# A change to a kernel

A Trainium2 kernel in raw Bass. Each change is traced through the code before it is run; then its result is given, and at the end why.

## The kernel

This version passes the check below. Parts that the changes do not touch are left out, as marked.

~~~python
from contextlib import ExitStack
import concourse.bass as bass
from concourse import mybir
f32, bf16, i32, i16 = mybir.dt.float32, mybir.dt.bfloat16, mybir.dt.int32, mybir.dt.int16
ALU = mybir.AluOpType
ACT = mybir.ActivationFunctionType
AX = mybir.AxisListType
ENG = mybir.EngineType
P = 128
CH = 16
GR = 4
AR = 8
TABLES = 8
MASKED = 1.0e30
NOTHING = 1.0e29
LN_EPS = BN_EPS = 1e-5
def gnn_kernel(nc, x, src, dst, ea, ew, w0, b0, g0, be0, wq, bq, wk, bk, wv, bv, we, wskip, bskip,
               g1, be1, w2, b2, w3, wself, out):
    N, F = x.shape
    E = src.shape[0]
    ED = ea.shape[1]
    assert F == P
    W = (N + P - 1) // P
    NP = W * P
    T = (E + P - 1) // P
    assert T % GR == 0
    GN = T // GR + W - 1
    PB = (GN * GR + P - 1) // P
    PC = PB * P
    GQ = PC // GR
    NCH = PC // CH
    assert NCH % 2 == 0
    X1 = 1 + ED
    FX = F + X1
    XP = 3 * X1
    XX = 3 * XP
    SCALE = float(F) ** -0.5
    FAR = 1 << 13
    assert FAR >= NP + P
    FULL = N // P
    REST = N - FULL * P
    BLK = [(b, min(4, W - b)) for b in range(0, W, 4)]
    NB = len(BLK)
    QB = [(b, min(3, W - b)) for b in range(0, W, 3)]
    NQ = len(QB)
    assert N % 2 == 0
    FW = N // 2
    FP = T + FW - 1
    NBK = (FP + 63) // 64
    FB = NBK // 2
    assert FB * P == FP and FP == NBK * 64
    FA = (FW + P - 1) // P
    J = 2 * W
    HB = 16
    NPL = NBK // 4
    NPRE = NBK - NPL
    PRE_CH = NPRE * 4
    PRE_N = PRE_CH * 4
    ALL_CH = NBK * 4
    ALL_N = ALL_CH * 4
    AK = W + 2
    def dram(name, shape, dt):
        return nc.dram_tensor(name, shape, dt).ap()
    W1 = W + 1
    ROWS = P * W1
    def by_partition(t):
        return t.rearrange("(p w) f -> p w f", p=P)
    src_t, dst_all = dram("src_tiles", [PC, P], i32), dram("dst_tiles", [PC + 1, P], i32)
    dst_t = dst_all[0:PC, :]
    ew_t, ea_t = dram("weight_tiles", [PC, P], f32), dram("attr_tiles", [PC, P * ED], f32)
    ea_p = dram("attr_pairs", [PC, P * ED], f32)
    ea_x = dram("attr_parts", [GQ, XP, GR, P], bf16)
    q_d = dram("window_queries", [P, W, P], f32)
    x_d = dram("window_query_extras", [3, X1, NP], bf16)
    loc_p = dram("local_dst_pairs", [PC, P], bf16)
    win_d = dram("window_of_pair", [PC, 1], i16)
    table = dram("gather_table", [ROWS, F], f32)
    tile_rows = dram("tile_rows", [PC, 2 * P], i32)
    adj_d = dram("adjacency_blocks", [NBK, P, W * P], bf16)
    cols_d = dram("pair_columns", [P, 5, FP], bf16)
    turned_d = dram("turned_nodes_kept", [P, NP], f32)
    bw_d = dram("weighted_blocks", [NBK, 64, J, P], f32)
    sums_d = dram("attention_sums", [(W + AR) * P, FX], f32)
    agg_d = [dram(f"node_sums{l}", [AK * P, F], f32) for l in range(2)]
    ctx = ExitStack()
    with ctx:
        def sb(name, shape, dt=f32):
            return ctx.enter_context(nc.sbuf_tensor(name, shape, dt))
        def sem(name):
            return ctx.enter_context(nc.semaphore(name))
        X = sb("X", [P, W, F])
        NH = max(W * F, CH * FX + CH * P + GR * P + AR * FX)
        NR1 = max((3 * W * FX + 1) // 2, 5 * CH * P, 4 * PC, FB * 2 * P, (3 * W * P + 1) // 2, 2 * TABLES * 4 * P)
        hflat = sb("H", [P, NH])[:, :]
        H = hflat[:, 0:W * F].rearrange("p (w f) -> p w f", f=F)
        HT = sb("HT", [P, max(NP, 2 * P * ED + PC, 2 * PC, 3 * CH * P)])[:, :]
        accflat = sb("ACC", [P, max(W * FX, 2 * PC + FW + 1, 4 * PC, 3 * FP // 2)])[:, :]
        ACC = accflat[:, 0:W * FX].rearrange("p (w f) -> p w f", f=FX)
        r1 = sb("R1", [P, NR1])[:, :]
        R2 = sb("R2", [P, 2 * CH * P], f32)
        G = sb("G", [P, CH, FX])
# ... lines 102 to 127 left out
        WT = sb("WT", [P, 3, P])
        C = sb("C", [P, FX])
        VX = sb("VX", [P, X1])
        VXT = sb("VXT", [X1, P])
        xbias = sb("xbias", [X1, 1])
        r2b = R2[:, :].bitcast(bf16)
        def pairs(ap):
            return ap.rearrange("p (b e) -> p b e", e=P)
        rows_dst, rows_src = (pairs(accflat[:, k * PC:(k + 1) * PC]) for k in (2, 3))
        rows_locb = pairs(G[:, :, :].rearrange("p j f -> p (j f)")[:, 0:PC // 2].bitcast(bf16))
# ... lines 138 to 145 left out
        ea_parts = ea_flat.rearrange("p (a j e) -> p j a e", j=3, a=X1)
        assert at + XP * P // 2 <= NH
        rows_srcf = pairs(R2[:, 4 * P:4 * P + PC])
        prep = sb("prep", [P, 4 * PB + 3 * (W - 1)])
# ... lines 150 to 195 left out
        w_first = R2[:, at:at + NBK]
        assert at + NBK <= 2 * CH * P
        fine_rows = r1[:, 0:FB * 2 * P].rearrange("p (b k e) -> p b k e", k=2, e=P)
        fine_dst, fine_src = fine_rows[:, :, 0, :], fine_rows[:, :, 1, :]
# ... lines 200 to 208 left out
        hot_v = r2b[:, 2 * P * HB:2 * P * HB + 2 * J * HB].rearrange("p (u g j q) -> p u g j q", u=2, g=HB // 2, j=J)
        assert 2 * (P + J) * HB <= 4 * CH * P
        ramp = G[:, :, :].rearrange("p j f -> p (j f)").bitcast(bf16)[:, 0:2 * P].rearrange("p (j q) -> p j q", q=2)
        adj = htb[:, 0:2 * W * P].rearrange("p (u w c) -> p u w c", u=2, w=W)
# ... lines 213 to 217 left out
        QT = accflat[:, 0:NP]
        QK = QT.rearrange("p (w n) -> p w n", n=P)
# ... lines 220 to 222 left out
        GT = r1[:, at:at + 2 * GR * P].rearrange("p (u j e) -> p u j e", u=2, j=GR)
        at += 2 * GR * P
        GX = r1[0:XX, at:at + AR * GR * P // 2].bitcast(bf16).rearrange("p (u m) -> p u m", u=AR)
        at += AR * GR * P // 2
        masked = r1[:, at:at + 3 * GR * P].rearrange("p (k m) -> p k m", k=3)
        BEHIND = at + 3 * GR * P
        assert BEHIND <= NR1
        penalty = r2b[:, 2 * CH * P:4 * CH * P].rearrange("p (u j e) -> p u j e", u=2, j=CH)
        G_att = [G[:, :, :], hflat[:, 0:CH * FX].rearrange("p (j f) -> p j f", f=FX)]
# ... lines 232 to 234 left out
        ET = hflat[:, at:at + GR * P].rearrange("p (j n) -> p j n", n=P)
        at += GR * P
        sums = hflat[:, at:at + AR * FX].rearrange("p (j f) -> p j f", f=FX)
        assert at + AR * FX <= NH
        queries = R2[:, 0:AR * P].rearrange("p (j n) -> p j n", n=P)
        extras = [l2[0:XX, j * P // 2:(j + 1) * P // 2].bitcast(bf16) for j in range(AR)]
        winrow = R2[:, 0:PC // 2].bitcast(i16)
        EXT = r1[0:X1, 0:NP]
        FG = (FB + 3) // 4
# ... lines 244 to 246 left out
        w_rem = accflat[:, at:at + 4 * P]
        assert at + 4 * P <= accflat.shape[1] and PC + 6 * P <= cols_pc.shape[1]
        BW_load = [o[:, 0:NP] for o in (accflat, r1)]
        assert FP // 2 + J * HB // 2 <= cols_pc.shape[1] and 5 * J * HB <= 4 * CH * P
        hot_s2 = G[:, :, :].rearrange("p j f -> p (j f)")[:, 0:P * HB].bitcast(bf16).rearrange("p (u g j q) -> p u g j q", u=2, g=HB // 2, j=P)
        ramp2 = G[:, :, :].rearrange("p j f -> p (j f)")[:, P * HB:P * HB + P].bitcast(bf16).rearrange("p (j q) -> p j q", q=2)
# ... lines 253 to 266 left out
        at += 320
        assert at <= accflat.shape[1]
        staged = [HT[0:J, k * HB * P:(k + 1) * HB * P] for k in range(3)]
        staged2 = [hflat[0:J, k * HB * P:(k + 1) * HB * P] for k in range(3)]
        assert 3 * HB * P <= NP
        at = BEHIND
        hot_sa = r1[:, at:at + P * HB].bitcast(bf16).rearrange("p (u g j q) -> p u g j q", u=2, g=HB // 2, j=P)
        at += P * HB
        assert at <= NR1 and NP == W * F
        H3T = r1[:, 0:NP]
        AGT = hflat[:, 0:NP]
        unordered = sb("unordered", [P, 1], i32)
        psum = ctx.enter_context(nc.psum_tensor("psum", [P, 8, 512], f32))
        def bank4(b):
            return psum[:, b, :].rearrange("p (k f) -> p k f", f=P)
        def dep(s):
            return psum[:, s // 3, (s % 3) * FX:(s % 3 + 1) * FX]
        words_p = psum[:, 4, 0:320].rearrange("p (u k) -> p u k", u=2)
        columns_p = psum[:, 4, 0:320].bitcast(bf16).rearrange("p (u k q) -> p u k q", u=2, k=5)
# ... lines 286 to 392 left out
        s_wo = sem("weighted_one_hots_written")
        s_wb = sem("weighted_adjacency_built")
        s_we = sem("weighted_adjacency_copied")
        s_hx = [sem("weight_or_node_rows_gathered0"), sem("weight_or_node_rows_gathered1")]
        s_pc = [sem("pair_columns_loaded0"), sem("pair_columns_loaded1")]
        s_bst = [sem(f"weighted_pairs_stored{k}") for k in range(3)]
        s_tm = sem("sources_multiplied")
        s_ta = sem("sources_added")
        s_out = sem("output_stored")
        block = ctx.enter_context(nc.Block())
        TAIL = T * P - E
        assert 0 < TAIL and 0 < REST
        def fills(t, fill, m, end):
            for r0, r1_, c0 in [(T - 1, T, (P - TAIL) * m)] + [(r, min(r + P, end), 0) for r in range(T, end, P)]:
                for c in range(c0, P * m, P):
                    n = min(P, P * m - c)
                    yield t[r0:r1_, c:c + n], fill[0:r1_ - r0, 0:n]
        dst_fills = list(fills(dst_all, far[:, :], 1, PC + 1))
        src_ew_fills = list(fills(src_t, zeros[:, :].bitcast(i32), 1, PC)) + list(fills(ew_t, zeros[:, :], 1, PC))
        attr_fills = list(fills(ea_t, zeros[:, :], ED, PC))
        WEIGHTS = 16 * (7 + 1 + 9 + 3)
        DST_PADS, PADS, ATTR_PADS = 16 * (1 + len(dst_fills)), 16 * (2 + len(src_ew_fills)), 16 * (1 + len(attr_fills))
        def load_windows(eng, first, n):
            return nc.values_load_multi_w_load_instructions(
                win[0:1, bass.ds(first, n)], engines=[eng], min_val=0, max_val=W - 1,
                skip_runtime_bounds_check_because="a count of at most W - 1 boundaries")[1]
        def load_flag(eng):
            return nc.values_load_multi_w_load_instructions(
                unordered[0:1, 0:1], engines=[eng], min_val=0, max_val=P,
                skip_runtime_bounds_check_because="a count of partitions")[1][0]
        assert PC % CH == 0 and GN >= 2 * AR
        def slot(p):
            return G_att[p // CH % 2][:, p % CH, :]
        def load_places(first, n):
            return nc.values_load_multi_w_load_instructions(
                put[0:1, bass.ds(first, n)], engines=[ENG.SP], min_val=0, max_val=W + AR - 1,
                skip_runtime_bounds_check_because="a window's number, or one of the places after them")[1]
        COLS_READY = 16 * (2 + FG)
        STEPS = GN + 5
        assert 2 * STEPS - 5 >= PRE_N
        LATE = NPL * 16
        SENDS = NB * (NPRE - 2)
        def builds_until(n):
            return PRE_N + min(LATE, (LATE * n + SENDS - 1) // SENDS)
        def builds_after(n):
            return range(builds_until(n), builds_until(n + 1))
        def one_hots_at(q):
            return 4 * (q - PRE_CH) * SENDS // LATE - 9
        def one_hots_before(n):
            return [(q, k) for q in range(PRE_CH, ALL_CH) for k in range(5) if one_hots_at(q) + 2 * k == n]
        @block.sync
        def _(sp):
            sp.dma_start(dst_t.rearrange("r e -> (r e)")[0:E], dst).then_inc(s_padd, 16)
            sp.wait_ge(s_const, 1)
            for part, value in dst_fills:
                sp.dma_start(part, value).then_inc(s_padd, 16)
            sp.wait_ge(s_padd, DST_PADS)
            linear = dst_all.rearrange("r e -> (r e)")
            for o, flat in ((dst_l, linear[0:PC * P]), (next_l, linear[1:PC * P + 1])):
                sp.dma_start(o, flat.rearrange("(p c) -> p c", p=P)).then_inc(s_lin, 16)
            sp.dma_start(tile_end[:, :].unsqueeze(2), ends_of_tiles, allow_slow_non_contiguous=True).then_inc(s_tdst, 16)
            sp.dma_start(src_t.rearrange("r e -> (r e)")[0:E], src).then_inc(s_pad, 16)
            sp.dma_start(ew_t.rearrange("r e -> (r e)")[0:E], ew).then_inc(s_pad, 16)
            for part, value in src_ew_fills:
                sp.dma_start(part, value).then_inc(s_pad, 16)
            sp.dma_start(X[:, 0:FULL, :], x[0:FULL * P, :].rearrange("(w p) f -> p w f", p=P)).then_inc(s_x, 16)
            sp.dma_start(X[0:REST, FULL, :], x[FULL * P:N, :]).then_inc(s_x, 16)
            sp.wait_ge(s_order, 1)
            sp.wait_ge(s_pad, PADS)
            sp.dma_start(tile_rows[:, 0:P], dst_t).then_inc(s_pad, 16)
            sp.dma_start(tile_rows[:, P:2 * P], src_t).then_inc(s_pad, 16)
            sp.wait_ge(s_toff, 2)
            sp.dma_start(win_d.rearrange("(b p) a -> p b a", p=P), wofi[:, :].unsqueeze(2),
                         allow_slow_non_contiguous=True).then_inc(s_pw, 16)
            sp.wait_ge(s_loc, 1)
            sp.dma_start(loc_p.rearrange("(b p) e -> p b e", p=P), rows_locb).then_inc(s_pw, 16)
            sp.wait_ge(s_pw, 32)
            sp.wait_ge(s_srcf, 1)
            sp.wait_ge(s_ftv, FG)
# ... lines 472 to 502 left out
            for u in range(2):
                sp.wait_ge(s_eaw[u], 16 * len(range(u, PB, 2)))
            def load_rows(c):
                if c >= 2:
                    sp.wait_ge(s_mem, c - 1)
                rows = loc_p[c * CH:(c + 1) * CH, :].rearrange("(a j) e -> a (j e)", a=1)
                sp.dma_start(locrow[:, c % 2, :], rows.broadcast_to([P, CH * P])).then_inc(s_lr[c % 2], 16)
            def load_attrs(m):
                if m >= 4:
                    sp.wait_ge(s_use, 2 * m - 6)
                h = m % 2 * CH // 2
                sp.dma_start(G_att[m // 2 % 2][:, h:h + CH // 2, F + 1:FX],
                             ea_p[m * CH // 2:(m + 1) * CH // 2, :].rearrange("j (e a) -> e j a", a=ED)).then_inc(s_ea[m % 4], 16)
            def load_queries(k):
                if k >= AR:
                    sp.wait_ge(s_row, k - AR + 1)
                number = numbers[k % GR]
                sp.dma_start(queries[:, k % AR, :], q_d[:, bass.ds(number, 1), :].rearrange("p a c -> p (a c)")).then_inc(s_qw[k % AR], 16)
                extra = x_d.rearrange("i a (w n) -> (i a) w n", n=P)[:, bass.ds(number, 1), :].broadcast_to([XP, 3, P])
                sp.dma_start(extras[k % AR], extra).then_inc(s_qw[k % AR], 16)
                parts = ea_x[k].rearrange("r j e -> r (j e)").unsqueeze(0).broadcast_to([3, XP, GR * P])
                sp.dma_start(GX[:, k % AR, :], parts).then_inc(s_qw[k % AR], 16)
            def put_sums(k):
                sp.wait_ge(s_acc, k + 1)
                sp.dma_start(sums_d.rearrange("(w n) f -> n w f", n=P)[:, bass.ds(places[k % GR], 1), :].rearrange("n a f -> n (a f)"),
                             sums[:, k % AR, :]).then_inc(s_fl[k % AR], 16)
            sp.wait_ge(s_trc, 2 * NB)
            sp.dma_start(turned_d, HT[:, 0:NP]).then_inc(s_x, 16)
            for b, (w0_, n) in enumerate(BLK):
                sp.wait_ge(s_qh, 2 * b + 2)
                sp.dma_start(q_d[:, w0_:w0_ + n, :], QK[:, w0_:w0_ + n, :]).then_inc(s_qd, 16)
                sp.wait_ge(s_qx, 2 * b + 2)
                sp.dma_start(x_d[:, :, w0_ * P:(w0_ + n) * P].rearrange("i a m -> a i m"), QX3[:, :, w0_ * P:(w0_ + n) * P]).then_inc(s_qd, 16)
            sp.wait_ge(s_att, 1)
            for c in range(2):
                load_rows(c)
            for m in range(4):
                load_attrs(m)
            sp.wait_ge(s_qd, 32 * NB)
            def load_columns(i):
                o = columns_a if i < NPRE else columns2
                if i not in (0, 1, NPRE, NPRE + 1):
                    sp.wait_ge(s_wo, 4 * i - 4)
                sp.dma_start(o[:, i % 2], cols_d[:, :, 64 * i:64 * i + 64]).then_inc(s_pc[i % 2], 16)
            def store_pairs(c):
                sp.wait_ge(s_we, 4 * c + 4)
                o = staged2[c % 3]
                sp.dma_start(bw_d[c // 4][HB * (c % 4):HB * (c % 4 + 1)].rearrange("q m c -> m q c"),
                             o.rearrange("m (q c) -> m q c", c=P)).then_inc(s_bst[c % 3], 16)
            for i in range(2):
                load_columns(i)
            sp.wait_ge(s_axw, 16 * GR * PB)
            AHEAD = 8
            for k in range(STEPS + AHEAD):
                if k < GN:
                    if k % GR == 0:
                        numbers = load_windows(ENG.SP, k, GR)
                    load_queries(k)
                g = k - AHEAD
                if k % 8 == 6 and 2 <= (k + 2) // 8 < NPRE:
                    load_columns((k + 2) // 8)
                if g in range(GN):
                    if g % GR == 0:
                        places = load_places(g, GR)
                    put_sums(g)
                    if g % 4 == 0 and (g // 4 + 2) * GR < GN:
                        load_rows(g // 4 + 2)
                    if g % 2 == 1 and 2 * (g // 2 + 4) < GN:
                        load_attrs(g // 2 + 4)
            for k in range(AR):
                sp.wait_ge(s_fl[k], 16 * len(range(k, GN, AR)))
            sp.wait_ge(s_wb, PRE_N)
            for k in range(3):
                sp.wait_ge(s_bst[k], 16 * len(range(k, PRE_CH, 3)))
            for c in range(4):
                w0_, w1_ = 4 * (NB * c // 4), min(W, 4 * (NB * (c + 1) // 4))
                sp.dma_start(ACC[:, w0_:w1_, :], sums_d[w0_ * P:w1_ * P, :].rearrange("(w n) f -> n w f", n=P)).then_inc(s_ea[c], 16)
            sp.wait_ge(s_acc, GN)
            sp.dma_start(HT[:, 0:NP], turned_d).then_inc(s_x, 16)
            for i in (NPRE, NPRE + 1):
                load_columns(i)
            def load_block(i):
                if i >= 2:
                    sp.wait_ge(s_tm, NB * (i - 1))
                if i >= NPRE:
                    for k in range(3):
                        sp.wait_ge(s_bst[k], 16 * len(range(k, 4 * i + 4, 3)))
                sp.dma_start(BW_load[i % 2], bw_d[i].rearrange("q (d w) c -> (q d) (w c)", d=2)).then_inc(s_al[i % 2], 16)
            sp.wait_ge(s_trc, 4 * NB)
            load_block(0)
            sp.wait_ge(s_mo, 2 * NB)
            load_block(1)
            sp.wait_ge(s_h, 3)
            sp.dma_start(by_partition(table)[:, 0:W, :], H).then_inc(s_tab, 16)
            stored, wanted = PRE_CH, NPRE + 2
            for i in range(2, NBK):
                load_block(i)
                while stored < ALL_CH and 4 * stored + 4 <= builds_until(NB * (i - 1)):
                    store_pairs(stored)
                    stored += 1
                while wanted < NBK and one_hots_at(4 * wanted) <= NB * (i + 2):
                    load_columns(wanted)
                    wanted += 1
            assert stored == ALL_CH and wanted == NBK
            sp.wait_ge(s_h, 4)
            for u in range(2):
# ... lines 609 to 669 left out
            def gather_attrs(k):
                if k == 0:
                    pool.wait_ge(s_pade, ATTR_PADS)
                    pool.wait_ge(s_hsplit, 1)
                if k >= 2:
                    pool.wait_ge(s_eaw[k % 2], 16 * (k // 2))
                    pool.wait_ge(s_arl, 2 * k - 3)
                tile = bass.IndirectOffsetOnAxis(ap=toff[:, k:k + 1], axis=0)
                pool.indirect_dma_start(out=rows_ea[:, k % 2, :], out_offset=None, in_=ea_t, in_offset=tile).then_inc(s_eag[k % 2], 16)
            def gather_weights(r):
                g = r // 4
                if g >= 2:
                    pool.wait_ge(s_ft, 2 * FG + g - 1)
                tile = bass.IndirectOffsetOnAxis(ap=toff_f[:, r:r + 1], axis=0)
                pool.indirect_dma_start(out=ew_rows[:, g % 2, r % 4, :], out_offset=None, in_=ew_t, in_offset=tile).then_inc(s_hx[g % 2], 16)
            def add_nodes(l):
                for b in range(NBK):
                    first = pool.value_load(node0[0:1, b:b + 1], min_val=0, max_val=2 * FW - 2)
                    pool.wait_ge(s_me, l * NBK + b + 1)
                    if l * NBK + b > 0:
                        pool.wait_ge(s_pd, 16 * (l * NBK + b))
                    pool.dma_start(agg_d[l][bass.ds(first, P), :], node_s[:, b % 2, :], accum_op=ALU.add).then_inc(s_pd, 16)
                    if l == 0 and b % 4 == 3 and b // 4 < PB:
                        gather_attrs(b // 4)
                    if l == 0 and b < FB:
                        gather_weights(b)
# ... lines 696 to 714 left out
        def _(v):
            steps = [0]
            def step(ins):
                steps[0] += 1
                ins.then_inc(s_d, 1)
                v.wait_ge(s_d, steps[0])
            def tt(o, a, b, op):
                return v.tensor_tensor(o, a, b, op)
            def ts(o, a, s1, s2, op0, op1=ALU.bypass):
                return v.tensor_scalar(o, a, s1, s2, op0, op1)
            def reduce(o, a, op=ALU.add):
                return v.tensor_reduce(out=o, in_=a, op=op, axis=AX.X)
            v.wait_ge(s_iota, 2)
            step(v.tensor_copy(iota[:, :], iota_i[:, :]))
# ... lines 729 to 764 left out
            def placing(done, base, k, m):
                n = [0]
                def do(ins):
                    n[0] += 1
                    ins.then_inc(done, 1)
                    v.wait_ge(done, base + k * m + n[0])
                return do
            with v.If(load_flag(ENG.DVE) > 0):
                do = placing(s_vp, 0, 0, 0)
# ... lines 774 to 883 left out
            PG = (PB + 3) // 4
# ... lines 885 to 934 left out
            def pair_one_hots(q):
                u, at = q % 2, slice(q * HB, (q + 1) * HB)
                if q >= 2:
                    v.wait_ge(s_bm, 2 * q - 2)
                twos = "p (g q) -> p g q"
                tt(hot_s[:, u], sl_c[:, at].rearrange(twos, q=2).unsqueeze(2).broadcast_to([P, HB // 2, P, 2]),
                   ramp.unsqueeze(1).broadcast_to([P, HB // 2, P, 2]), ALU.is_equal)
                tt(hot_v[:, u], val_c[:, at].rearrange(twos, q=2).unsqueeze(2).broadcast_to([P, HB // 2, J, 2]),
                   ramp[:, 0:J, :].unsqueeze(1).broadcast_to([P, HB // 2, J, 2]), ALU.is_equal).then_inc(s_o1, 1)
            def add_parts(l, b):
                n = l * NBK + b
                v.wait_ge(s_ag, n + 1)
                if n >= 2:
                    v.wait_ge(s_mg, n - 1)
                ts(merge_s[:, b % 2, :], iota[:, :], mcol[:, b:b + 1], None, ALU.is_equal)
                reduce(sum_s[:, b % 2, :], psum[:, 4 + b % 2, 0:3 * F].rearrange("p (k f) -> p f k", k=3)).then_inc(s_zr, 1)
# ... lines 951 to 961 left out
            def attr_rest(k):
                v.wait_ge(s_ahm, 2 * k + 1)
                tt(ea_rem, rows_ea[:, k % 2, :].rearrange("p (e a) -> p a e", a=ED), ea_parts[:, 0, 1:X1, :], ALU.subtract).then_inc(s_arl, 1)
            def attr_low(k):
                v.wait_ge(s_ahm, 2 * k + 2)
                tt(ea_parts[:, 2, 1:X1, :], ea_rem, ea_parts[:, 1, 1:X1, :], ALU.subtract).then_inc(s_arl, 1)
            def weight_parts(g):
                n = min(4, FB - 4 * g) * P
                v.wait_ge(s_fts, FG + g + 1)
                tt(w_rem[:, 0:n], psum[:, 7, 0:n], w_parts[:, 0, 0:n], ALU.subtract).then_inc(s_ftv, 1)
                v.wait_ge(s_ftv, FG + 2 * g + 1)
                step(v.tensor_copy(w_parts[:, 1, 0:n], w_rem[:, 0:n]))
                tt(w_parts[:, 2, 0:n], w_rem[:, 0:n], w_parts[:, 1, 0:n], ALU.subtract).then_inc(s_ftv, 1)
# ... lines 975 to 992 left out
            def batch_norm(l, use, gamma, beta):
# ... lines 994 to 1008 left out
                for b, (w0_, n) in enumerate(BLK):
                    v.wait_ge(s_bt, l * NB + b + 1)
                    full = n if w0_ + n < W else n - 1
                    if full:
                        o = X[:, w0_:w0_ + full, :]
# ... lines 1014 to 1020 left out
            for u in range(2):
                v.wait_ge(s_eaw[u], 16 * len(range(u, PB, 2)))
            v.wait_ge(s_axw, 16 * GR * PB)
            layer_norm(1)
# ... lines 1025 to 1059 left out
            def mask_rows(c):
                v.wait_ge(s_lr[c % 2], 16 * (c // 2 + 1))
                ts(penalty[:, c % 2], pairs(locrow[:, c % 2, :]), row[:, 0:1], MASKED, ALU.not_equal, ALU.mult).then_inc(s_mem, 1)
            def hot_step(q, k):
                i = q // 4
                beside = q < PRE_CH
                u, at = q % 2, slice(q % 4 * HB, (q % 4 + 1) * HB)
                columns = (columns_p if beside else columns2)[:, i % 2, :, at]
                hs = (hot_sa if beside else hot_s2)[:, u]
                hv = hot_va if beside else hot_v2
                hw = (hot_wa if beside else hot_w)[u]
                rp = ramp_a if beside else ramp2
                twos = "p (g q) -> p g q"
                if k == 0:
                    if q % 4 == 0:
                        v.wait_ge(s_pc[i % 2], 16 * (i // 2 + 1))
                        if beside:
                            step(ts(words_p[:, i % 2].bitcast(i32), words_a[:, i % 2], 0, None, ALU.logical_shift_right))
                    if q >= 2:
                        v.wait_ge(s_wb, 4 * q - 4)
                    tt(hs, columns[:, 1].rearrange(twos, q=2).unsqueeze(2).broadcast_to([P, HB // 2, P, 2]),
                       rp.unsqueeze(1).broadcast_to([P, HB // 2, P, 2]), ALU.is_equal)
                elif k == 1:
                    if q >= 1:
                        v.wait_ge(s_wo, q)
                    tt(hv, columns[:, 0].rearrange(twos, q=2).unsqueeze(2).broadcast_to([P, HB // 2, J, 2]),
                       rp[:, 0:J, :].unsqueeze(1).broadcast_to([P, HB // 2, J, 2]), ALU.is_equal).then_inc(s_hv, 1)
                else:
                    if k == 2:
                        v.wait_ge(s_hv, q + 1)
                    ins = tt(hw[k - 2], hv, columns[:, k].rearrange(twos, q=2).unsqueeze(2).broadcast_to([P, HB // 2, J, 2]), ALU.mult)
                    if k == 4:
                        ins.then_inc(s_wo, 1)
            v.wait_ge(s_qd, 32 * NB)
            step(v.tensor_copy(ramp_a, iota[:, :].unsqueeze(2).broadcast_to([P, P, 2])))
            mask_rows(0)
            for k in range(GN + 5):
                p, q = k - 1, k - 4
                if p in range(GN):
                    if p:
                        v.wait_ge(s_min, p)
                    tt(oldm[:, p % CH:p % CH + 1], newm[:, (p - 1) % CH:(p - 1) % CH + 1], anew[:, p:p + 1], ALU.max).then_inc(s_nmo, 1)
                if q in range(GN):
                    v.wait_ge(s_use, q + 1)
                    v.wait_ge(s_c, q + 1)
                    if q:
                        v.wait_ge(s_acc, q)
                    if q >= AR:
                        v.wait_ge(s_fl[q % AR], 16 * (q // AR))
                    v.scalar_tensor_tensor(sums[:, q % AR, :], sums[:, (q - 1) % AR, :], corr[:, q % CH:q % CH + 1],
                                           psum[:, 6, 0:FX], ALU.mult, ALU.add).then_inc(s_acc, 1)
                if p in range(GN):
                    v.wait_ge(s_row, p + 1)
                    if p >= 3:
                        v.wait_ge(s_et, p - 2)
                    if p * GR % CH == 0:
                        v.wait_ge(s_mem, p * GR // CH + 1)
                    v.wait_ge(s_nmo, p + 1)
                    at = p * GR % CH
                    v.tensor_tensor_reduce(out=masked[:, p % 3, :], in0=psum[:, 3, :],
                                           in1=penalty[:, p * GR // CH % 2, at:at + GR, :].rearrange("p j e -> p (j e)"),
                                           scale=1.0, scalar=oldm[:, p % CH:p % CH + 1],
                                           op0=ALU.add, op1=ALU.min, accum_out=newm[:, p % CH:p % CH + 1]).then_inc(s_min, 1)
                    if k % 4 == 2 and (k // 4 + 1) * CH < GN * GR:
                        mask_rows(k // 4 + 1)
                    v.wait_ge(s_min, p + 1)
                    ts(dif[:, p % CH:p % CH + 1], newm[:, p % CH:p % CH + 1], oldm[:, p % CH:p % CH + 1], stay[:, p:p + 1],
                       ALU.subtract, ALU.min).then_inc(s_dif, 1)
                if k < 2 * PRE_CH:
                    for j in range(2) if k % 2 == 0 else range(2, 5):
                        hot_step(k // 2, j)
            v.wait_ge(s_acc, GN)
            den = lns[:, 0, :]
            for b, (w0_, n) in enumerate(BLK):
                c = next(c for c in range(4) if b < NB * (c + 1) // 4)
                if b == NB * c // 4:
                    at = slice(w0_, min(W, 4 * (NB * (c + 1) // 4)))
                    v.wait_ge(s_ea[c], 16 * len(range(c, (GN + 1) // 2, 4)) + 16)
                    step(ts(den[:, at], ACC[:, at, F], 1.0e-37, None, ALU.max))
                    step(v.reciprocal(den[:, at], den[:, at]))
                o = ACC[:, w0_:w0_ + n, :]
                tt(o, o, den[:, w0_:w0_ + n].unsqueeze(2).broadcast_to([P, n, FX]), ALU.mult).then_inc(s_agn, 1)
            v.wait_ge(s_agn, NB)
            batch_norm(1, 1, cols[:, 5:6], cols[:, 6:7])
            layer_norm(2)
            v.sem_inc(s_h, 1)
            step(v.tensor_copy(ramp2, iota[:, :].unsqueeze(2).broadcast_to([P, P, 2])))
            def add_sources(n):
                w0_, k = BLK[n % NB]
                o = HT[:, w0_ * P:(w0_ + k) * P]
                v.wait_ge(s_tm, n + 1)
                if n < NB:
                    v.tensor_copy(o, psum[:, 5 + n % 3, 0:k * P]).then_inc(s_ta, 1)
                else:
                    v.wait_ge(s_ta, n - NB + 1)
                    tt(o, o, psum[:, 5 + n % 3, 0:k * P], ALU.add).then_inc(s_ta, 1)
            for n in range(-9, NB * NBK):
                for q, k in one_hots_before(n):
                    hot_step(q, k)
                if n >= 0:
                    add_sources(n)
            def add_blocks(use):
                for b, (w0_, n) in enumerate(BLK):
                    v.wait_ge(s_mo, use * NB + b + 1)
                    o = X[:, w0_:w0_ + n, :]
                    tt(o, o, bank4(2 + b % 2)[:, 0:n, :], ALU.add).then_inc(s_moc, 1)
                v.wait_ge(s_moc, (use + 1) * NB)
            add_blocks(2)
            layer_norm(3)
            v.sem_inc(s_h, 1)
# ... lines 1170 to 1180 left out
        def _(t):
            def mm(o, lhs_t, rhs, start=True, stop=True):
                return nc.tensor.matmul(o, lhs_t, rhs, start=start, stop=stop)
            t.wait_ge(s_w, WEIGHTS)
            t.wait_ge(s_const, 1)
# ... lines 1186 to 1221 left out
            PG = (PB + 3) // 4
            def to_columns(a, rows):
                for g in range(PG):
                    n = min(4, PB - 4 * g)
                    for j in range(n):
                        last_ins = nc.tensor.transpose(bank4(g)[:, j, :], rows[:, 4 * g + j, :], ident[:, :])
                    last_ins.then_inc(s_pt, 1)
            assert PG <= 4
            t.wait_ge(s_fval, 1)
            for g in range((FB + 3) // 4):
# ... lines 1232 to 1252 left out
            def build(b, u):
                n = 8 * b + u
                if u % 2 == 0:
                    t.wait_ge(s_o1, n // 2 + 1)
                if n >= 2:
                    t.wait_ge(s_ev, n - 1)
                for k in range(8):
                    q = 8 * (u % 2) + k
                    last_ins = mm(psum[:, 2 * (u % 2) + k // 4, k % 4 * P:k % 4 * P + J],
                                  hot_s[:, n // 2 % 2, q // 2, :, q % 2], hot_v[:, n // 2 % 2, q // 2, :, q % 2])
                last_ins.then_inc(s_bm, 1)
            def aggregate(l, b, block, windows):
                for w in windows:
                    last_ins = mm(psum[:, 4 + b % 2, 0:3 * F], block[:, w, :], H3[:, w, :, :].rearrange("p k f -> p (k f)"),
                                  start=w == 0, stop=w == W - 1)
                if w == W - 1:
                    last_ins.then_inc(s_ag, 1)
            def merge(l, b):
                n = l * NBK + b
                t.wait_ge(s_zr, n + 1)
                if l == 0 and n >= 1:
                    t.wait_ge(s_me, n)
                if l == 1:
                    t.wait_ge(s_me, n - 1)
                mm(psum[:, 6 + b % 2 * l, 0:F], merge_s[:, b % 2, :], sum_s[:, b % 2, :]).then_inc(s_mg, 1)
            def transposes(use, view, given=None, rows=P):
                t.wait_ge(s_trc, use * NB)
                for b, (w0_, n) in enumerate(BLK):
                    if given is not None:
                        t.wait_ge(given, b + 1)
                    if b >= 2:
                        t.wait_ge(s_trc, use * NB + b - 1)
                    for j in range(n):
                        last_ins = nc.tensor.transpose(bank4(b % 2)[0:rows, j, :], view(w0_ + j), ident[:, :])
                    last_ins.then_inc(s_tr, 1)
            def products(use, emit):
                t.wait_ge(s_moc, use * NB)
                for b, (w0_, n) in enumerate(BLK):
                    if b >= 2:
                        t.wait_ge(s_moc, use * NB + b - 1)
                    emit(2 + b % 2, w0_, n).then_inc(s_mo, 1)
            def transposes_back(l):
                t.wait_ge(s_bn, l + 1)
                for b, (w0_, n) in enumerate(BLK):
                    if b >= 2:
                        t.wait_ge(s_btc, l * NB + b - 1)
                    for j in range(n):
                        w = w0_ + j
                        m = min(P, N - w * P)
                        last_ins = nc.tensor.transpose(bank4(4 + b % 2)[0:m, j, :], HT[:, w * P:w * P + m], ident[:, :])
                    last_ins.then_inc(s_bt, 1)
            def turn_weights(g):
                n = min(4, FB - 4 * g)
                t.wait_ge(s_hx[g % 2], 16 * sum(min(4, FB - 4 * h) for h in range(g % 2, g + 1, 2)))
                if g >= 1:
                    t.wait_ge(s_ftv, FG + 2 * g - 1)
                for j in range(n):
                    last_ins = nc.tensor.transpose(bank4(7)[:, j, :], ew_rows[:, g % 2, j, :], ident[:, :])
                last_ins.then_inc(s_ft, 1)
# ... lines 1312 to 1337 left out
                    t.wait_ge(s_qx, 2 * b - 3)
                    t.wait_ge(s_qh, 2 * b - 2)
                mm(psum[:, 4 + b % 2, 0:n * P], C[:, 0:F], HT[:, w0_ * P:(w0_ + n) * P])
                mm(psum[0:X1, 6 + b % 2, 0:n * P], C[:, F:FX], HT[:, w0_ * P:(w0_ + n) * P]).then_inc(s_q, 1)
            t.wait_ge(s_qx, 2 * NB)
            t.wait_ge(s_qh, 2 * NB)
            t.wait_ge(s_att, 1)
            def build_weighted(n):
                beside = n < PRE_N
                q, i = n // 4, n % 4
                hs, hw = (hot_sa, hot_wa) if beside else (hot_s2, hot_w)
                bank = (1, 2, 7)[n % 3] if beside else n % 3
                if i == 0:
                    t.wait_ge(s_wo, q + 1)
                if n >= 3:
                    t.wait_ge(s_we, n - 2)
                for k in range(4):
                    r = 4 * i + k
                    for part in range(3):
                        last_ins = mm(bank4(bank)[0:J, k, :], hw[q % 2][part][:, r // 2, :, r % 2],
                                      hs[:, q % 2, r // 2, :, r % 2], start=part == 0, stop=part == 2)
                last_ins.then_inc(s_wb, 1)
            for k in range(STEPS):
                if k - 4 in range(GN):
                    t.wait_ge(s_etc, k - 3)
                    if k % 2 == 0:
                        t.wait_ge(s_ea[(k - 4) // 2 % 4], 16 * ((k - 4) // 8 + 1))
                    if k >= 5:
                        t.wait_ge(s_acc, k - 4)
                    for j in range(GR):
                        last_ins = mm(psum[:, 6, 0:FX], ET[:, j, :], slot(GR * (k - 4) + j), start=j == 0, stop=j == GR - 1)
                    last_ins.then_inc(s_use, 1)
                if k - 3 in range(GN):
                    t.wait_ge(s_exp, k - 2)
                    if k >= 4:
                        t.wait_ge(s_etc, k - 3)
                    for j in range(GR):
                        last_ins = nc.tensor.transpose(bank4(5)[:, j, :], masked[:, (k - 3) % 3, j * P:(j + 1) * P], ident[:, :])
                    last_ins.then_inc(s_et, 1)
                if 2 * k - 5 in range(PRE_N):
                    build_weighted(2 * k - 5)
                if k - 1 in range(GN):
                    t.wait_ge(s_gt, k)
                    if k >= 2:
                        t.wait_ge(s_min, k - 1)
                    t.wait_ge(s_qw[(k - 1) % AR], 48 * ((k - 1) // AR + 1))
                    o = psum[:, 3, :]
                    mm(o, extras[(k - 1) % AR], GX[:, (k - 1) % AR, :], stop=False)
                    last_ins = mm(o, queries[:, (k - 1) % AR, :], GT[:, (k - 1) % 2, :, :].rearrange("p j e -> p (j e)"), start=False)
                    last_ins.then_inc(s_row, 1)
                if k in range(GN):
                    t.wait_ge(s_g[k % 8], 64 * (k // 8 + 1))
                    if k >= 1:
                        t.wait_ge(s_gt, k)
                    for j in range(GR):
                        last_ins = nc.tensor.transpose(bank4(0)[:, j, :], slot(GR * k + j)[:, 0:F], ident[:, :])
                    last_ins.then_inc(s_t, 1)
                if 2 * k - 4 in range(PRE_N):
                    build_weighted(2 * k - 4)
            transposes(2, lambda w: ACC[:, w, 0:F], s_agn)
            transposes(3, lambda w: ACC[:, w, F:FX], rows=X1)
            t.wait_ge(s_trc, 4 * NB)
            def attention_out(bank, w, n):
                nodes = slice(w * P, (w + n) * P)
                o = psum[:, bank, 0:n * P]
                mm(o, WT[:, 0, :], AGT[:, nodes], stop=False)
                mm(o, VXT[:, :], EXT[:, nodes], start=False, stop=False)
                return mm(o, WT[:, 1, :], HT[:, nodes], start=False)
            t.wait_ge(s_x, 64)
            products(1, attention_out)
            transposes_back(1)
            t.wait_ge(s_h, 3)
            t.wait_ge(s_btc, 2 * NB)
            def send(n):
                w0_, k = BLK[n % NB]
                b = n // NB
                if n % NB == 0:
                    t.wait_ge(s_hx[b % 2], 16 * sum(min(4, FB - 4 * h) for h in range(b % 2, FG, 2)) + 16 * (b // 2 + 1))
                    t.wait_ge(s_al[b % 2], 16 * (b // 2 + 1))
                if n >= 3:
                    t.wait_ge(s_ta, n - 2)
                mm(psum[:, 5 + n % 3, 0:k * P], h_node[:, b % 2, :], BW_load[b % 2][:, w0_ * P:(w0_ + k) * P]).then_inc(s_tm, 1)
            for n in range(NB * NBK):
                send(n)
                for m in builds_after(n):
                    build_weighted(m)
            t.wait_ge(s_ta, NB * NBK)
            def scattered_out(bank, w, n):
                for j in range(n):
                    o = bank4(bank)[:, j, :]
                    mm(o, HT[:, (w + j) * P:(w + j + 1) * P], WT[:, 2, :], stop=False)
                    ins = mm(o, ones[0:1, :], b2row[:, :], start=False)
                return ins
            products(2, scattered_out)
            t.wait_ge(s_hsplit, 2)
            for b in range(NBK + 1):
                if b < NBK:
                    t.wait_ge(s_al[b % 3], 16 * (NBK // 2 * (b % 3 < 2) + b // 3 + 1))
# ... lines 1436 to 1446 left out
            def plain_out(bank, w, n):
                for j in range(n):
                    o = bank4(bank)[:, j, :]
                    mm(o, HT[:, (w + j) * P:(w + j + 1) * P], Wm[:, 5, :], stop=False)
                    ins = mm(o, H3T[:, (w + j) * P:(w + j + 1) * P], Wm[:, 6, :], start=False)
                return ins
            products(3, plain_out)
        @block.scalar
        def _(act):
            def activation(o, a, f, **kw):
                return nc.scalar.activation(o, a, f, **kw)
            for k, m in enumerate((w0, wq, wv, wskip, w2, w3, wself)):
                act.dma_start(Wm[:, k, :], m).then_inc(s_w, 16)
# ... lines 1460 to 1483 left out
            def layer_norm(l):
                act.wait_ge(s_lnc, l + 1)
                activation(HT[:, 0:NP], hflat[:, 0:NP], ACT.Square).then_inc(s_lnq, 1)
                act.wait_ge(s_lnv, l + 1)
                activation(lns[:, 2, :], lns[:, 1, :], ACT.Sqrt).then_inc(s_lns, 1)
# ... lines 1489 to 1495 left out
            def copy_nodes(l, b):
                n = l * NBK + b
                act.wait_ge(s_mg, n + 1)
                if n >= 2:
                    act.wait_ge(s_pd, 16 * (n - 1))
                activation(node_s[:, b % 2, :], psum[:, 6 + b % 2 * l, 0:F], ACT.Copy).then_inc(s_me, 1)
            def attr_high(k):
                act.wait_ge(s_eag[k % 2], 16 * (k // 2 + 1))
                if k >= 1:
                    act.wait_ge(s_axw, 16 * GR * k)
                activation(ea_parts[:, 0, 1:X1, :], rows_ea[:, k % 2, :].rearrange("p (e a) -> p a e", a=ED), ACT.Copy).then_inc(s_ahm, 1)
            def attr_middle(k):
                act.wait_ge(s_arl, 2 * k + 1)
                activation(ea_parts[:, 1, 1:X1, :], ea_rem, ACT.Copy).then_inc(s_ahm, 1)
            def weights_high(g):
                n = min(4, FB - 4 * g) * P
                act.wait_ge(s_ft, 2 * FG + g + 1)
                if g >= 1:
                    act.wait_ge(s_vs, 16 * (2 + g))
                activation(w_parts[:, 0, 0:n], psum[:, 7, 0:n], ACT.Copy).then_inc(s_fts, 1)
# ... lines 1516 to 1537 left out
            def copy_blocks(use, o, rows=P):
                for b, (w0_, n) in enumerate(BLK):
                    act.wait_ge(s_tr, use * NB + b + 1)
                    activation(o[:, w0_ * P:(w0_ + n) * P], psum[0:rows, b % 2, 0:n * P], ACT.Copy).then_inc(s_trc, 1)
            def sum_products(use, o, func, bias):
                for b, (w0_, n) in enumerate(BLK):
                    end = min((w0_ + n) * P, N)
                    act.wait_ge(s_mo, use * NB + b + 1)
                    activation(o[:, w0_ * P:end], psum[:, 2 + b % 2, 0:end - w0_ * P], func, bias=bias,
                               accum_out=bsum[:, b:b + 1]).then_inc(s_moc, 1)
            def batch_norm(l, func, scratch):
                act.wait_ge(s_bnc, l + 1)
                activation(scratch[:, 0:N], HT[:, 0:N], ACT.Square, bias=bns[:, 1:2], accum_out=bns[:, 2:3]).then_inc(s_bnq, 1)
                act.wait_ge(s_bnv, l + 1)
                activation(bns[:, 3:4], bns[:, 3:4], ACT.Sqrt).then_inc(s_bns, 1)
                act.wait_ge(s_bna, l + 1)
                activation(HT[:, 0:N], HT[:, 0:N], func, bias=bns[:, 5:6], scale=bns[:, 4:5]).then_inc(s_bn, 1)
            copy_blocks(0, HT)
            sum_products(0, HT, ACT.Identity, cols[:, 0:1])
            for u in range(2):
                act.wait_ge(s_eaw[u], 16 * len(range(u, PB, 2)))
            act.wait_ge(s_axw, 16 * GR * PB)
            batch_norm(0, ACT.Relu, hflat)
            layer_norm(1)
            copy_blocks(1, HT)
            for b, (w0_, n) in enumerate(BLK):
                act.wait_ge(s_q, b + 1)
                activation(QX3[:, 0, w0_ * P:(w0_ + n) * P], psum[0:X1, 6 + b % 2, 0:n * P], ACT.Identity,
                           bias=xbias[:, 0:1]).then_inc(s_qh, 1)
                activation(QT[:, w0_ * P:(w0_ + n) * P], psum[:, 4 + b % 2, 0:n * P], ACT.Identity,
                           bias=cols[:, 7:8]).then_inc(s_qh, 1)
            act.wait_ge(s_att, 1)
            act.wait_ge(s_qd, 32 * NB)
            oldm, newm, dif, corr = (att[:, k, :] for k in range(4))
            def copy_weighted(n):
                act.wait_ge(s_wb, n + 1)
                if n == 0:
                    act.wait_ge(s_x, 48)
                c, i = n // 4, n % 4
                if i == 0 and c >= 3:
                    act.wait_ge(s_bst[c % 3], 16 * (c // 3))
                o = (staged if n < PRE_N else staged2)[c % 3]
                activation(o[:, i * 4 * P:(i + 1) * 4 * P], psum[0:J, (1, 2, 7)[n % 3] if n < PRE_N else n % 3, :], ACT.Copy).then_inc(s_we, 1)
            def store_pairs_beside(c):
                act.wait_ge(s_we, 4 * c + 4)
                act.dma_start(bw_d[c // 4][HB * (c % 4):HB * (c % 4 + 1)].rearrange("q m c -> m q c"),
                              staged[c % 3].rearrange("m (q c) -> m q c", c=P)).then_inc(s_bst[c % 3], 16)
            for k in range(STEPS):
                if k - 3 in range(GN):
                    act.wait_ge(s_et, k - 2)
                    if k >= 4:
                        act.wait_ge(s_use, k - 3)
                    activation(ET, bank4(5), ACT.Copy).then_inc(s_etc, 1)
                if k % 2 == 1 and (k - 5) // 2 in range(PRE_CH):
                    store_pairs_beside((k - 5) // 2)
                if k - 2 in range(GN):
                    p = k - 2
                    act.wait_ge(s_min, p + 1)
                    e = masked[:, p % 3, :]
                    activation(e, e, ACT.Exp, bias=newm[:, p % CH:p % CH + 1], scale=-1.0).then_inc(s_exp, 1)
                    act.wait_ge(s_dif, p + 1)
                    activation(corr[:, p % CH:p % CH + 1], dif[:, p % CH:p % CH + 1], ACT.Exp).then_inc(s_c, 1)
                for n in (2 * k - 6, 2 * k - 5):
                    if n in range(PRE_N):
                        copy_weighted(n)
                if k in range(GN):
                    act.wait_ge(s_t, k + 1)
                    if k >= 2:
                        act.wait_ge(s_row, k - 1)
                    activation(GT[:, k % 2], bank4(0), ACT.Copy).then_inc(s_gt, 1)
            for k in range(3):
                act.wait_ge(s_bst[k], 16 * len(range(k, PRE_CH, 3)))
            copy_blocks(2, AGT)
            copy_blocks(3, EXT, rows=X1)
            sum_products(1, HT, ACT.Relu, cols[:, 4:5])
            batch_norm(1, ACT.Identity, AGT)
            layer_norm(2)
            act.wait_ge(s_h, 3)
            act.wait_ge(s_tab, 48)
            for m in range(PRE_N, ALL_N):
                copy_weighted(m)
            layer_norm(3)
            act.wait_ge(s_h, 4)
            activation(H3[:, :, 0, :], H, ACT.Copy).then_inc(s_hhi, 1)
            for b in range(NBK):
                copy_nodes(1, b)
            copy_blocks(4, HT)
            copy_blocks(5, H3T)
_INS = ["x", "src", "dst", "edge_attr_10", "edge_weight", "L0_gnn_weight", "L0_gnn_bias", "L0_gnn_gamma",
        "L0_gnn_beta", "L1_gnn_Wq", "L1_gnn_bq", "L1_gnn_Wk", "L1_gnn_bk", "L1_gnn_Wv", "L1_gnn_bv",
        "L1_gnn_We", "L1_gnn_Wskip", "L1_gnn_bskip", "L1_gnn_gamma", "L1_gnn_beta", "L2_gnn_W",
        "L2_gnn_b", "L3_gnn_W", "L3_gnn_W_self"]
def kernel(**inputs):
    import numpy as _np
    import concourse.bacc as _bacc
    from concourse import mybir as _mybir
    from concourse.bass_utils import run_bass_kernel_spmd as _run
    nc = _bacc.Bacc("TRN2", target_bir_lowering=False, num_devices=1)
    arrays, args = {}, []
    for name in _INS:
        a = _np.ascontiguousarray(inputs[name])
        arrays[f"in_{name}_dram"] = a
        args.append(nc.dram_tensor(f"in_{name}_dram", a.shape, _mybir.dt.from_np(a.dtype), kind="ExternalInput").ap())
    shape = inputs["x"].shape
    args.append(nc.dram_tensor("out_0_dram", shape, _mybir.dt.float32, kind="ExternalOutput").ap())
    gnn_kernel(nc, *args)
    r = _run(nc, [arrays], core_ids=[0])
    return r.results[0]["out_0_dram"]
~~~

## The check

Each version is built for the chip and then run in the instruction-level simulator with its race detector on. The run must end, and the outputs must be finite and agree with the reference within bounds. A version can fail by a data race, a semaphore race, a deadlock, NaN or inf, wrong values, a read of memory that it has not written, or a refusal by the build. The simulator fills memory that was never written with NaN and refuses most reads of bytes that still belong to an earlier tile.

## Change 1, to the kernel above

~~~diff
--- before.py
+++ after.py
@@ -52,7 +52,7 @@
     FA = (FW + P - 1) // P
     J = 2 * W
     HB = 16
-    NPL = NBK // 4
+    NPL = (NBK + 11) // 12 // 2 * 2
     NPRE = NBK - NPL
     PRE_CH = NPRE * 4
     PRE_N = PRE_CH * 4
@@ -429,7 +429,10 @@
                 skip_runtime_bounds_check_because="a window's number, or one of the places after them")[1]
         COLS_READY = 16 * (2 + FG)
         STEPS = GN + 5
-        assert 2 * STEPS - 5 >= PRE_N
+        ROUNDS = 2 * PRE_CH + 5
+        assert ROUNDS >= STEPS
+        def rounds_of(k):
+            return range(k * ROUNDS // STEPS, (k + 1) * ROUNDS // STEPS) if k < STEPS else range(0)
         LATE = NPL * 16
         SENDS = NB * (NPRE - 2)
         def builds_until(n):
@@ -559,8 +562,9 @@
                         numbers = load_windows(ENG.SP, k, GR)
                     load_queries(k)
                 g = k - AHEAD
-                if k % 8 == 6 and 2 <= (k + 2) // 8 < NPRE:
-                    load_columns((k + 2) // 8)
+                for v in rounds_of(k):
+                    if v % 8 == 6 and 2 <= (v + 2) // 8 < NPRE:
+                        load_columns((v + 2) // 8)
                 if g in range(GN):
                     if g % GR == 0:
                         places = load_places(g, GR)
@@ -1125,9 +1129,10 @@
                     v.wait_ge(s_min, p + 1)
                     ts(dif[:, p % CH:p % CH + 1], newm[:, p % CH:p % CH + 1], oldm[:, p % CH:p % CH + 1], stay[:, p:p + 1],
                        ALU.subtract, ALU.min).then_inc(s_dif, 1)
-                if k < 2 * PRE_CH:
-                    for j in range(2) if k % 2 == 0 else range(2, 5):
-                        hot_step(k // 2, j)
+                for u in rounds_of(k):
+                    if u < 2 * PRE_CH:
+                        for j in range(2) if u % 2 == 0 else range(2, 5):
+                            hot_step(u // 2, j)
             v.wait_ge(s_acc, GN)
             den = lns[:, 0, :]
             for b, (w0_, n) in enumerate(BLK):
@@ -1374,8 +1379,10 @@
                     for j in range(GR):
                         last_ins = nc.tensor.transpose(bank4(5)[:, j, :], masked[:, (k - 3) % 3, j * P:(j + 1) * P], ident[:, :])
                     last_ins.then_inc(s_et, 1)
-                if 2 * k - 5 in range(PRE_N):
-                    build_weighted(2 * k - 5)
+                beside = [n for u in rounds_of(k) for n in (2 * u - 5, 2 * u - 4)]
+                for n in beside[0:len(beside) // 2]:
+                    if n in range(PRE_N):
+                        build_weighted(n)
                 if k - 1 in range(GN):
                     t.wait_ge(s_gt, k)
                     if k >= 2:
@@ -1392,8 +1399,9 @@
                     for j in range(GR):
                         last_ins = nc.tensor.transpose(bank4(0)[:, j, :], slot(GR * k + j)[:, 0:F], ident[:, :])
                     last_ins.then_inc(s_t, 1)
-                if 2 * k - 4 in range(PRE_N):
-                    build_weighted(2 * k - 4)
+                for n in beside[len(beside) // 2:]:
+                    if n in range(PRE_N):
+                        build_weighted(n)
             transposes(2, lambda w: ACC[:, w, 0:F], s_agn)
             transposes(3, lambda w: ACC[:, w, F:FX], rows=X1)
             t.wait_ge(s_trc, 4 * NB)
@@ -1588,8 +1596,9 @@
                     if k >= 4:
                         act.wait_ge(s_use, k - 3)
                     activation(ET, bank4(5), ACT.Copy).then_inc(s_etc, 1)
-                if k % 2 == 1 and (k - 5) // 2 in range(PRE_CH):
-                    store_pairs_beside((k - 5) // 2)
+                for u in rounds_of(k):
+                    if u % 2 == 1 and (u - 5) // 2 in range(PRE_CH):
+                        store_pairs_beside((u - 5) // 2)
                 if k - 2 in range(GN):
                     p = k - 2
                     act.wait_ge(s_min, p + 1)
@@ -1597,9 +1606,10 @@
                     activation(e, e, ACT.Exp, bias=newm[:, p % CH:p % CH + 1], scale=-1.0).then_inc(s_exp, 1)
                     act.wait_ge(s_dif, p + 1)
                     activation(corr[:, p % CH:p % CH + 1], dif[:, p % CH:p % CH + 1], ACT.Exp).then_inc(s_c, 1)
-                for n in (2 * k - 6, 2 * k - 5):
-                    if n in range(PRE_N):
-                        copy_weighted(n)
+                for u in rounds_of(k):
+                    for n in (2 * u - 6, 2 * u - 5):
+                        if n in range(PRE_N):
+                            copy_weighted(n)
                 if k in range(GN):
                     act.wait_ge(s_t, k + 1)
                     if k >= 2:
~~~

### Trace

1. The hunks in order.
 - `NPL` changes from `NBK // 4` to an even count near `NBK / 12`, so `NPRE`, `PRE_CH` and `PRE_N` grow. `LATE`, `SENDS`, `builds_until` and `one_hots_at` follow.
 - The assert is replaced by `ROUNDS = 2 * PRE_CH + 5` and `rounds_of(k)`, which spreads `ROUNDS` rounds over `STEPS` steps.
 - sync: `load_columns` is driven by round `v` (`columns_a`, `s_pc`, `s_wo`).
 - vector: `hot_step` is driven by round `u` (`s_hv`, `s_wo`, `s_wb`, PSUM bank 4 words).
 - tensor: the builds of a step are collected in `beside` and split into halves (banks 1, 2, 7; `s_wb`, `s_we`).
 - scalar: `store_pairs_beside` runs over the rounds (`s_we`, `s_bst`), then `copy_weighted` runs over the rounds (`s_wb`, `s_we`).

2. Sizes. N and E are not printed, but asserts bound them. `assert 3 * HB * P <= NP` gives 6144 <= 128 W, so W >= 48. `assert PG <= 4` gives PB <= 16, so PC <= 2048 and GN <= 512, hence `STEPS` <= 517. `T + 4(W - 1)` = 4 GN <= 2048, so T <= 1860 at W = 48.
 A consistent sample is N = 6250, W = 49, T = 1740. Then FP = 1740 + 3125 - 1 = 4864 = 76 * 64, NBK = 76, GN = 435 + 48 = 483 and STEPS = 488. The old assert holds: 971 >= 16 * 57 = 912.
 New values: NPL = 87 // 12 // 2 * 2 = 6, NPRE = 70, PRE_CH = 280, PRE_N = 1120, ROUNDS = 565.

3. Do steps with two rounds exist for other legal sizes? ROUNDS is about 7.33 NBK and NBK about T/64 + W, so ROUNDS is about 0.115 T + 7.33 W against STEPS of about 0.25 T + W. ROUNDS exceeds STEPS whenever T is below about 47 W, and T <= 1860 with W >= 48 satisfies that. Even at T near 1860 the figures are about 565 against 517. Some steps therefore carry two rounds, and the mapping is not the identity.

4. Coverage at the end. The last useful rounds are: hot steps u = 559, build 1119 = 2 * 562 - 5, copy 1119 = 2 * 562 - 5, store c = 279 at u = 563, columns v = 550. All lie below 565, and `rounds_of` partitions 0..564 with no gap. Nothing is dropped.

5. sync columns. `load_columns(i)` waits `s_wo >= 4 * i - 4`, which frees the half that block i - 2 used. At v = 14, i = 2 waits for 4 chunks, whose last one is vector round 7. The sync step holding round 14 is later than the vector step holding round 7, and sums wait only on older steps (`AHEAD` = 8). That reading closes.

6. vector against tensor in a two-round step {u0, u0 + 1}. For even u = 2q, `v.wait_ge(s_wb, 4 * q - 4)` needs builds through 2u - 5. If u0 is even, that is build 2u0 - 5, in the tensor's first half, ahead of the row matmul. If u0 is odd, the even round is u0 + 1 and needs build 2u0 - 3, first of the second half. That build needs chunk q - 1 for u0 = 2q + 1, finished in an earlier step. Build 2u0 - 2 = 4q then needs chunk q, written in vector round u0, whose latest wait on the tensor is for `s_row`, issued by the tensor before its second half. No cycle here.

7. tensor against scalar copies. `build_weighted(n)` waits `s_we >= n - 2`. The first half (2u0 - 5, 2u0 - 4) needs copies through 2u0 - 7, which belong to round u0 - 1 of the previous step. The second half needs copies through 2u0 - 5, which are round u0's own and are issued by the scalar engine in the same step. So the scalar engine must reach its copies in that step.

8. What stands before those copies on the scalar queue? The order in step k is: ET copy, then all stores of the step, then the exponentials, then all copies of the step, then the GT copy. The store does `act.wait_ge(s_we, 4 * c + 4)` with c = (u - 5) // 2 for odd u, so it waits for 2u - 6 copies, numbers 0 to 2u - 7. Those are exactly the copies of rounds up to u - 1, since round u - 1 ends with 2(u - 1) - 5 = 2u - 7. With one round a step, round u - 1 belongs to the preceding step and the wait is met exactly, with no slack.

9. Is round u - 1 still in an earlier step now? If a step holds {u0, u0 + 1} with u0 even, the odd round u = u0 + 1 stores first, and round u0's copies come later in the same step. With the sample: k = 6 gives 6 * 565 // 488 = 6 and 7 * 565 // 488 = 8, so `rounds_of(6)` is 6, 7. Steps 0 to 5 each hold their own number.
 Copies issued by the end of step 5 are rounds 3 (n = 0, 1), 4 (n = 2, 3) and 5 (n = 4, 5), so `s_we` reaches 6. In step 6, u = 6 is even and stores nothing. u = 7 gives c = 1, and `store_pairs_beside(1)` waits `s_we >= 8`.
 Copies 6 and 7 are round 6's (2 * 6 - 6, 2 * 6 - 5) and stand behind this wait on the same scalar stream.

10. Can anything else raise `s_we`? In the printed lines only `copy_weighted` does so, by `.then_inc(s_we, 1)`, and it is called on the scalar engine alone. The Trainium skill's overview page gives each engine its own instruction stream and program counter, so a stream cannot pass its own unmet wait. The scalar engine stops at 6 of 8.
 Others follow: the tensor stalls on `s_we` or `s_gt`, the vector on `s_row` or `s_use`, and sync on `s_acc`.

11. Does the failure depend on the sample? A fatal step needs an even first round. The gap between first rounds of double steps takes two neighbouring whole numbers (7 or 8 here), and an odd gap flips the parity, so even first rounds occur over the tens of double steps. For the sample it is the first double step.

12. Late phase. SENDS = 13 * 68 = 884 and LATE = 96, so about 36.8 sends fall per chunk. `one_hots_at(q) + 8` comes one send before the chunk's first build. By sync iteration NPRE - 1, `builds_until(NB * (NPRE - 2))` equals ALL_N, so every store precedes `load_block(NPRE)`. NPRE + 2 = 72 starts `wanted`, and its count ends at NBK. This part is coherent but never reached. Lines left out of batch_norm and layer_norm do not bear on it.

13. Weighing. The column loads, hot steps and tensor halves close. The scalar store does not: it waits for copies that its own engine issues afterwards, on every schedule, early in the attention loop and before any output. The forecast is a hang.

Verdict before the run: it deadlocks (chance of passing: 3 in 100).

### Result

The version deadlocked.

~~~text
DeadlockException: Deadlock detected!
simulate(): machine quiescent with 40 timeline(s) still parked — deadlock:
  core 0 I-12854: parked on SemWait { wait: SyncWait { sync_type: semaphore, id: 181, ant_name: Some("rows_used"), wait_mode: sem_ge_imm, wait_value: Some(2), wait_reg: None }, receive_overhead_ns: 8 }
  core 0 I-22065: parked on SemWait { wait: SyncWait { sync_type: semaphore, id: 181, ant_name: Some("rows_used"), wait_mode: sem_ge_imm, wait_value: Some(2), wait_reg: None }, receive_overhead_ns: 11 }
  core 0 I-44542: parked on SemWait { wait: SyncWait { sync_type: semaphore, id: 239, ant_name: Some("weighted_adjacency_copied"), wait_mode: sem_ge_imm, wait_value: Some(3), wait_reg: None }, receive_overhead_ns: 29 }
~~~

## Trying a fix

Steps 8 and 9 found it. In the cut message, `weighted_adjacency_copied` at 3 is `build_weighted(5)`: rounds 4 and 5 share a step, so store 0 awaits 4 while the count is 2. The two `rows_used` waits at 2 are likely `s_use` waits behind the stalled tensor queue.

~~~diff
--- before.py
+++ after.py
@@ -1597,7 +1597,4 @@
                         act.wait_ge(s_use, k - 3)
                     activation(ET, bank4(5), ACT.Copy).then_inc(s_etc, 1)
-                for u in rounds_of(k):
-                    if u % 2 == 1 and (u - 5) // 2 in range(PRE_CH):
-                        store_pairs_beside((u - 5) // 2)
                 if k - 2 in range(GN):
                     p = k - 2
@@ -1608,4 +1605,6 @@
                     activation(corr[:, p % CH:p % CH + 1], dif[:, p % CH:p % CH + 1], ACT.Exp).then_inc(s_c, 1)
                 for u in rounds_of(k):
+                    if u % 2 == 1 and (u - 5) // 2 in range(PRE_CH):
+                        store_pairs_beside((u - 5) // 2)
                     for n in (2 * u - 6, 2 * u - 5):
                         if n in range(PRE_N):
~~~

Each odd round u now stores after the copies of round u - 1 on the scalar queue, whichever step holds them, so its wait is for earlier work only. Reuse still closes: chunk c is first copied in round 2c + 3, and chunk c - 3 is stored in round 2c - 1. The tensor halves need only copies the scalar queue can reach. The remaining risk is the longer prefix or the sparser late phase meeting a hazard in lines left out. Chance of passing: 85 in 100.

The patched version passed the check.

The run confirms the cure: with the store moved behind the exponentials and into the copy loop, the attention loop and the late phase finish and the outputs agree; the patched version was not run on a chip. No wait is added and the whole change is kept. Given up is the early store: in single-round steps too, it now stands behind the exponentials and their waits. Reading `rows_used` as `s_use` was a marked guess at left-out lines.

## Why change 1 failed

An in-order queue may wait only for increments that other queues supply, or that stand earlier on its own. The store of odd round u counts every copy through round u - 1, and only the scalar queue issues copies. Before the change each step had one round, so those copies always stood in the preceding step. The rule comes from the code and the Trainium skill's own-instruction-stream statement. A chip would hang too (not run).

The trace in hindsight. The forecast before the first run was right, by the real cause. Steps 8 and 9 decided it, and they hold.

The shapes were a guess. The sample gave step 6, chunk 1 and "6 of 8"; the message implies step 4, chunk 0 and 2 of 4. So `ROUNDS` / `STEPS` is at least 1.2 and below 1.25, against about 1.16 in the sample. The mechanism is the same.

Of step 10's alternatives, the message shows the tensor engine's stall on `s_we`; the vector's is likely on `s_use`. The scalar engine's own wait is not among the three printed lines; it is worked out from the code. Step 12's late phase was never reached by the failing run; the patched version passed with it.

To carry over. When a loop's one round per step becomes several, re-check each wait that an in-order engine places ahead of its own increments: what the previous step supplied may now come later in the same step.
